# A change to a kernel

A Trainium2 kernel in Tile. Each change is traced through the code before it is run; then its result is given, and at the end why.

## The inputs

From the reference program:

~~~python
kernel_name = 'mk_seq_preln_d1_jaxref_r4_c6da50'
_drawn_inputs = setup_inputs
def setup_inputs(seed: int=0):
    np.random.seed(seed)
    _w = jnp.asarray
    def _L0_attn_setup():
        import jax, jax.numpy as jnp
        import numpy as np
        B, T, D = (4, 1024, 256)
        HD = 64
        H = D // HD
        C = 64
        key = jax.random.key(seed)
        k1, k2, k3 = jax.random.split(key, 3)
        out = jax.random.normal(k1, (B, T, D), jnp.float32)
        W_write = jax.random.normal(k2, (D, D), jnp.float32) * 0.03
        W_read = jax.random.normal(k3, (D, D), jnp.float32) * 0.03
        decay = jnp.full((H,), 4.6, jnp.float32)
        log_alpha = jnp.log(jnp.full((H,), 0.03, jnp.float32))
        return {'out': out, 'W_write': W_write, 'W_read': W_read, 'decay': decay, 'log_alpha': log_alpha}
    _L0_attn_in = _L0_attn_setup()
    def _L0_ffn_setup():
        import jax, jax.numpy as jnp
        import numpy as np
        NUM_EXPERTS = 8
        TOP_K = 2
        key = jax.random.key(seed)
        ks = jax.random.split(key, 6)
        B, S, D, F = (2, 512, 256, 1024)
        E = NUM_EXPERTS
        sd = 1.0 / np.sqrt(D)
        sf = 1.0 / np.sqrt(F)
        return {'x': jax.random.normal(ks[0], (B, S, D), dtype=jnp.float32), 'gate_w': jax.random.normal(ks[1], (E, D), dtype=jnp.float32) * sd, 'w1': jax.random.uniform(ks[2], (F, E, D), dtype=jnp.float32, minval=-sd, maxval=sd), 'b1': jax.random.uniform(ks[3], (E, F), dtype=jnp.float32, minval=-sd, maxval=sd), 'w2': jax.random.uniform(ks[4], (D, E, F), dtype=jnp.float32, minval=-sf, maxval=sf), 'b2': jax.random.uniform(ks[5], (E, D), dtype=jnp.float32, minval=-sf, maxval=sf)}
    _L0_ffn_in = _L0_ffn_setup()
    _d = {'L0_attn_out': _L0_attn_in['out'], 'L0_attn_W_write': _L0_attn_in['W_write'], 'L0_attn_W_read': _L0_attn_in['W_read'], 'L0_attn_decay': _L0_attn_in['decay'], 'L0_attn_log_alpha': _L0_attn_in['log_alpha'], 'L0_ffn_gate_w': _L0_ffn_in['gate_w'], 'L0_ffn_w1': _L0_ffn_in['w1'], 'L0_ffn_b1': _L0_ffn_in['b1'], 'L0_ffn_w2': _L0_ffn_in['w2'], 'L0_ffn_b2': _L0_ffn_in['b2']}
    _x0 = _d['L0_attn_out']
    _d['L0_attn_out'] = jax.random.normal(jax.random.fold_in(jax.random.key(seed), 1), (2, 2048, 256), dtype=_x0.dtype)
    del _x0
    return _d
def setup_inputs(seed=0):
    import zlib
    import numpy as np
    out = dict(_drawn_inputs(seed))
    spreads = {'L0_attn_decay': (4.599999904632568, 0.2), 'L0_attn_log_alpha': (-3.5065579414367676, 0.2)}
    factors = {'L0_ffn_b1': 8.0, 'L0_ffn_b2': 8.0}
    for name, (base, spread) in spreads.items():
        noise = np.random.default_rng([zlib.crc32(name.encode()), seed]).standard_normal(out[name].shape)
        drawn = base * np.exp(spread * noise) if base else spread * noise
        out[name] = jnp.asarray(drawn.astype(out[name].dtype))
    for name, factor in factors.items():
        out[name] = (out[name] * factor).astype(out[name].dtype)
    return out
~~~

## The kernel

This version passes the check below.

~~~python
from contextlib import ExitStack
import concourse.bass as bass
import concourse.tile as tile
from concourse import mybir
from concourse.ap import dram_disjoint_views
from concourse.bass import IndirectOffsetOnAxis, ds
from concourse.masks import make_identity
from concourse._compat import with_exitstack
F32 = mybir.dt.float32
I32 = mybir.dt.int32
AF = mybir.ActivationFunctionType
ALU = mybir.AluOpType
AX = mybir.AxisListType
PSUM = bass.MemoryType.PSUM
ENG = mybir.EngineType
P = 128
B, T, D = 2, 2048, 256
H, HD = 4, 64
E, F = 8, 1024
N = B * T
NC = T // P
G = 4
NG = N // (G * P)
FC = F // P
SB = 256
HB = SB // 2
RB = N + HB
ROW = D + E + 1
DUMMY = E * RB
EPS = 1e-5
def full_by(q):
    return max(0, -(-(2 * G * P * (q + 1) - E * (SB - 1)) // SB))
EARLY = [full_by(q) - (full_by(q - 1) if q else 0) for q in range(NG - 1)]
NEARLY = sum(EARLY)
NHALF = (2 * N + E * (HB - 1)) // HB - 2 * NEARLY
NDBL = (NHALF - E) // 2
NSGL = NHALF - 2 * NDBL
NMAX = NHALF // 2
NTILE = NEARLY + NDBL + NSGL
@with_exitstack
def block_kernel(
    ctx: ExitStack,
    tc: tile.TileContext,
    x: bass.AP,
    wwT: bass.AP,
    wrT: bass.AP,
    wr: bass.AP,
    decay: bass.AP,
    log_alpha: bass.AP,
    gateT: bass.AP,
    w1: bass.AP,
    b1: bass.AP,
    w2: bass.AP,
    b2: bass.AP,
    out: bass.AP,
    slots: bass.AP,
):
    nc = tc.nc
    keep = ctx.enter_context(tc.tile_pool(name="keep", bufs=1))
    grp = ctx.enter_context(tc.tile_pool(name="grp", bufs=2))
    chk = ctx.enter_context(tc.tile_pool(name="chk", bufs=2))
    sml = ctx.enter_context(tc.tile_pool(name="sml", bufs=2))
    tok = ctx.enter_context(tc.tile_pool(name="tok", bufs=3))
    ps_t = ctx.enter_context(tc.tile_pool(name="ps_t", bufs=1, space=PSUM))
    ps_m = ctx.enter_context(tc.tile_pool(name="ps_m", bufs=3, space=PSUM))
    ps_s = ctx.enter_context(tc.tile_pool(name="ps_s", bufs=1, space=PSUM))
    ps_y = ctx.enter_context(tc.tile_pool(name="ps_y", bufs=1, space=PSUM))
    def one(shape, dt, name):
        return keep.tile(shape, dt, name=name)
    w2_sb = one([P, E, FC * D], F32, "w2_sb")
    b1_sb = one([P, E, FC], F32, "b1_sb")
    def load_x(p):
        xin = chk.tile([P, B, D], F32, tag="xin", name=f"xin_{p}", bufs=3)
        nc.sync.dma_start(xin, x.rearrange("b t d -> t b d")[p * P : (p + 1) * P])
        return xin
    ctx.enter_context(tc.manual_schedule(engines={ENG.PE, ENG.DVE, ENG.Activation, ENG.Pool, ENG.SP}))
    wwg = one([P, 2, D + E], F32, "wwg")
    wrg = one([P, 2, D + E], F32, "wrg")
    dec = one([P, 6], F32, "dec")
    lal = one([P, 2], F32, "lal")
    wr_sb = chk.tile([P, 2, D], F32, tag="A", name="wr_sb")
    xins = {0: load_x(0)}
    nc.scalar.dma_start(dec, decay)
    nc.scalar.dma_start(lal, log_alpha)
    nc.sync.dma_start(wwg[:, :, :D], wwT.rearrange("(c p) o -> p c o", p=P))
    nc.scalar.dma_start(wwg[:, :, D:], gateT.rearrange("(c p) e -> p c e", p=P))
    xins[1] = load_x(1)
    nc.scalar.dma_start(wrg[:, :, :D], wrT.rearrange("(c p) o -> p c o", p=P))
    nc.scalar.dma_start(wr_sb, wr.rearrange("(c p) o -> p c o", p=P))
    def iota(t, pattern, base, step):
        nc.gpsimd.iota(t, pattern, base=base, channel_multiplier=step, allow_small_or_imprecise_dtypes=True)
        return t
    ident = one([P, P], F32, "ident")
    make_identity(nc, ident)
    expo = one([P, G], F32, "expo")
    nc.gpsimd.memset(expo, -0.5)
    age = iota(one([P, P], F32, "age"), [[1, P]], -1, -1)
    pos = iota(one([P, P], F32, "pos"), [[1, P]], 0, 0)
    left = iota(one([P, 1], F32, "left"), [[0, 1]], P - 1, -1)
    neg = one([P, 6], F32, "neg")
    nc.vector.tensor_scalar(neg, dec, -1.0, None, ALU.mult)
    mag = one([P, 6], F32, "mag")
    nc.vector.tensor_tensor(mag, dec, neg, ALU.max)
    lg = one([P, 6], F32, "lg")
    nc.scalar.activation(lg, mag, AF.Exp, scale=-1.0)
    alpha = one([P, 2], F32, "alpha")
    nc.scalar.activation(alpha, lal, AF.Exp)
    nc.vector.tensor_scalar(neg, neg, 0.0, None, ALU.max)
    nc.vector.tensor_scalar(age, age, 0.0, None, ALU.max)
    def decays():
        nc.vector.tensor_scalar(lg, lg, 1.0, None, ALU.add)
        nc.scalar.activation(lg, lg, AF.Ln)
        yield
        nc.vector.tensor_tensor(lg, lg, neg, ALU.add)
        nc.vector.tensor_scalar(lg, lg, -1.0, None, ALU.mult)
        nc.vector.tensor_scalar(g_w, lg[:, 0:H], left, None, ALU.mult)
        for h in range(H):
            nc.scalar.activation(dmask[:, h % 2, h // 2, :], age, AF.Exp, scale=lg[:, h : h + 1])
        dmask4 = dmask.rearrange("p j g c -> p (j g) c")
        nc.gpsimd.affine_select(
            out=dmask4, in_=dmask4, pattern=[[0, H], [1, P]], compare_op=ALU.is_gt,
            fill=0.0, base=0, channel_multiplier=-1,
        )
        nc.scalar.activation(g_w, g_w, AF.Exp)
        nc.scalar.activation(g_c, lg[:, 4:6], AF.Exp, scale=float(P))
        for hh in range(2):
            nc.scalar.activation(g_p[:, hh, :], pos, AF.Exp, scale=lg[:, 4 + hh : 5 + hh])
        yield
    dmask = one([P, 2, 2, P], F32, "dmask")
    g_p = one([P, 2, P], F32, "g_p")
    g_w = one([P, H], F32, "g_w")
    g_c = one([P, 2], F32, "g_c")
    ones = one([P, P], F32, "ones")
    before = one([P, P], F32, "before")
    state = [one([P, 2, P], F32, f"state_{b}") for b in range(B)]
    pcol = one([P, 1], F32, "pcol")
    ebase, e_of, rank_e = one([P, E], F32, "ebase"), one([P, E], F32, "e_of"), one([P, E], F32, "rank_e")
    carry, taken = one([P, E], F32, "carry"), one([P, E], F32, "taken")
    jj = one([P, NMAX], F32, "jj")
    token = one([P, NC, B], F32, "token")
    base_e = one([P, G, E], F32, "base_e")
    def setup_rest():
        nc.gpsimd.memset(ones, 1.0)
        for b in range(B):
            nc.gpsimd.memset(state[b], 0.0)
        iota(pcol, [[0, 1]], 0, 1)
        for half in range(SB // P):
            empty = one([P, ROW], F32, f"empty_{half}")
            nc.gpsimd.memset(empty, 0.0)
            nc.gpsimd.tensor_scalar(empty[:, ROW - 1 : ROW], pcol, float(N + half * P), None, ALU.add)
            nc.scalar.dma_start(slots[DUMMY + half * P : DUMMY + (half + 1) * P, :], empty)
            nc.scalar.dma_start(out[N + half * P : N + (half + 1) * P, :], empty[:, :D])
            empties.append(empty)
        nc.gpsimd.memset(before, 1.0)
        nc.gpsimd.affine_select(
            out=before, in_=before, pattern=[[1, P]], compare_op=ALU.is_gt,
            fill=0.0, base=0, channel_multiplier=-1,
        )
        iota(ebase, [[RB, E]], 0, 0)
        iota(e_of, [[1, E]], 0, 0)
        iota(rank_e, [[-1, E]], E, 0)
        nc.gpsimd.tensor_copy(carry, ebase)
        nc.gpsimd.tensor_copy(taken, ebase)
        iota(jj, [[1, NMAX]], 0, 0)
        iota(token, [[P, NC], [T, B]], 0, 1)
        nc.gpsimd.memset(base_e, 2.718281828459045)
        nc.scalar.dma_start(b1_sb, b1)
    empties = []
    slot_views = iter(dram_disjoint_views(slots, 2 * N // P + E + NTILE))
    out_views = iter(dram_disjoint_views(out, NC + 2 * NTILE))
    def behind(ins, names):
        for name in names:
            tc.add_manual_dep(
                ins.ins, name, mybir.DependencyInfo(mybir.DependencyClass.Sync, mybir.DependencyReason.DATA),
                reason="rows in DRAM",
            )
        names.clear()
    def wide(t, k):
        return t.unsqueeze(2).to_broadcast([P, t.shape[1], k])
    def by_e(t, n):
        return t.unsqueeze(1).to_broadcast([P, n, t.shape[1]])
    def rstd_of(var, n, name):
        ve = sml.tile([P, n], F32, tag=f"ve{n}", name=f"ve_{name}")
        nc.vector.tensor_scalar(ve, var, EPS, None, ALU.add)
        r = sml.tile([P, n], F32, tag=f"rstd{n}", name=f"rstd_{name}")
        nc.gpsimd.tensor_tensor(r, ve, expo[:, :n], ALU.pow)
        return ve, r
    def shift_of(mean, r, n, name):
        nm = sml.tile([P, n], F32, tag=f"shift{n}", name=f"shift_{name}")
        nc.vector.scalar_tensor_tensor(nm, mean, -1.0, r, ALU.mult, ALU.mult)
        return nm
    gsum = one([P, E], F32, "gsum")
    ys, wks, yTs, x1s, ups, stats2, rgs, wkgs = {}, {}, {}, {}, {}, {}, {}, {}
    landing = []
    def group_tiles(q):
        if q not in x1s:
            x1s[q] = grp.tile([P, G, D + E], F32, tag="x1", name=f"x1_{q}")
            stats2[q] = grp.tile([P, G, 2], F32, tag="mv2", name=f"mv2_{q}")
        return x1s[q], stats2[q]
    def norm_stats(p):
        xin = xins[p]
        st = sml.tile([P, B, 6], F32, tag="st", name=f"st_{p}")
        mv = sml.tile([P, B, 2], F32, tag="mv", name=f"mv_{p}", bufs=3)
        for b in range(B):
            nc.vector.bn_stats(st[:, b, :], xin[:, b, :])
            nc.vector.bn_aggr(mv[:, b, :], st[:, b, :])
        ups[p] = (mv, *rstd_of(mv[:, :, 1], B, f"a{p}"))
    def norm(p):
        q, at = p // 2, 2 * (p % 2)
        xin = xins.pop(p)
        mv, ve, rstd = ups[p]
        shift = shift_of(mv[:, :, 0], rstd, B, f"a{p}")
        y = chk.tile([P, B, D], F32, tag="y", name=f"y_{p}", bufs=3)
        for b in range(B):
            nc.vector.tensor_scalar(
                y[:, b, :], xin[:, b, :], rstd[:, b : b + 1], shift[:, b : b + 1], ALU.mult, ALU.add
            )
        wk = chk.tile([P, B, D], F32, tag="wk", name=f"wk_{p}")
        if p == 0:
            nc.gpsimd.memset(wk[0:1, :, :], 0.0)
        else:
            nc.sync.dma_start(wk[0:1, :, :], ys[p - 1][127:128, :, :])
        nc.sync.dma_start(wk[1:113, :, :], y[0:112, :, :])
        nc.sync.dma_start(wk[113:128, :, :], y[112:127, :, :])
        ys[p], wks[p] = y, wk
        if p + 2 < NC:
            xins[p + 2] = load_x(p + 2)
        up = sml.tile([P, B], F32, tag="up", name=f"up_{p}")
        nc.vector.tensor_scalar(up, rstd, 1.0, None, ALU.add)
        x1, _ = group_tiles(q)
        for b in range(B):
            nc.scalar.activation(
                x1[:, at + b, :D], xin[:, b, :], AF.Identity, bias=shift[:, b : b + 1], scale=up[:, b : b + 1]
            )
    def gate_parts(p):
        mv, ve, rstd = ups[p]
        std1 = sml.tile([P, B], F32, tag="std1", name=f"std1_{p}", bufs=3)
        nc.vector.tensor_tensor(std1, ve, rstd, ALU.mult)
        nc.vector.tensor_scalar(std1, std1, 1.0, None, ALU.add)
        mg = sml.tile([P, B, E], F32, tag="mg", name=f"mg_{p}", bufs=3)
        nc.vector.tensor_tensor(mg, wide(mv[:, :, 0], E), by_e(gsum, B), ALU.mult)
        ups[p] = (std1, mg)
    def transposes(p):
        yT = chk.tile([P, B, 2, P + 1], F32, tag="yT", name=f"yT_{p}")
        pt = ps_t.tile([P, B, 2, P], F32, tag="pt", name=f"pt_{p}")
        for b in range(B):
            for c in range(2):
                nc.tensor.transpose(pt[:, b, c, :], ys[p][:, b, c * P : (c + 1) * P], ident)
        if p == 0:
            nc.gpsimd.memset(yT[:, :, :, 0:1], 0.0)
            nc.vector.tensor_copy(yT[:, :, :, 1:], pt)
        else:
            nc.scalar.copy(yT[:, :, :, 0:1], yTs[p - 1][:, :, :, P : P + 1])
            nc.scalar.copy(yT[:, :, :, 1:], pt)
        yTs[p] = yT
    def scaled(p):
        easy = nc.gpsimd if p < 4 else nc.vector
        if p < NC - 1:
            wkg = chk.tile([P, B, H, HD], F32, tag="wkg", name=f"wkg_{p}", bufs=1)
            for b in range(B):
                easy.tensor_tensor(
                    wkg[:, b], wks[p][:, b, :].rearrange("p (h d) -> p h d", h=H),
                    g_w.unsqueeze(2).to_broadcast([P, H, HD]), ALU.mult,
                )
            wkgs[p] = wkg.rearrange("p b h d -> p b (h d)")
        if p:
            rg = chk.tile([P, B, 2, P], F32, tag="rg", name=f"rg_{p}", bufs=1)
            for b in range(B):
                easy.tensor_tensor(rg[:, b], yTs[p][:, b, :, 1:], g_p, ALU.mult)
            rgs[p] = rg
    def attention(p):
        q, at = p // 2, 2 * (p % 2)
        first, last = p == 0, p == NC - 1
        x1, mv2 = group_tiles(q)
        yT = yTs[p]
        vs, As, rdTs = {}, {}, {}
        for b in range(B):
            keys, now = yT[:, b, :, 0:P], yT[:, b, :, 1:]
            pv = ps_m.tile([P, D + E], F32, tag="pm", name=f"pv_{p}_{b}")
            for c in range(2):
                nc.tensor.matmul(pv, lhsT=now[:, c, :], rhs=wwg[:, c, :], start=(c == 0), stop=(c == 1))
            pS = ps_s.tile([P, 2, 512], F32, tag="pS", name=f"pS_{p}_{b}")
            for hh in range(2):
                for j in range(2):
                    r = slice(j * HD, (j + 1) * HD)
                    nc.tensor.matmul(
                        pS[:, j, hh * P : (hh + 1) * P], lhsT=keys[r, hh, :], rhs=now[r, hh, :],
                        start=True, stop=True,
                    )
            v = chk.tile([P, D + E], F32, tag="v", name=f"v_{p}_{b}")
            nc.scalar.copy(v, pv)
            A = chk.tile([P, 2, 2, P], F32, tag="A", name=f"A_{p}_{b}")
            nc.vector.tensor_tensor(
                A.rearrange("p j g c -> p j (g c)"), pS[:, :, : 2 * P],
                dmask.rearrange("p j g c -> p j (g c)"), ALU.mult,
            )
            vs[b], As[b] = v, A
            if b == 1 and not last:
                norm_stats(p + 1)
            yield
        for b in range(B):
            v, A = vs[b], As[b]
            pR = ps_m.tile([P, 2, P], F32, tag="pm", name=f"pR_{p}_{b}")
            for hh in range(2):
                if not first:
                    nc.tensor.matmul(
                        pR[:, hh, :], lhsT=state[b][:, hh, :], rhs=rgs[p][:, b, hh, :], start=True, stop=False,
                    )
                for j in range(2):
                    hs = slice((2 * hh + j) * HD, (2 * hh + j + 1) * HD)
                    nc.tensor.matmul(
                        pR[j * HD : (j + 1) * HD, hh, :], lhsT=v[:, hs], rhs=A[:, j, hh, :],
                        start=first, stop=True,
                    )
            rdT = chk.tile([P, 2, P], F32, tag="rdT", name=f"rdT_{p}_{b}")
            nc.scalar.copy(rdT, pR)
            rdTs[b] = rdT
            if b == 0 and not last:
                norm(p + 1)
            if not last:
                pW = ps_m.tile([P, 2, P], F32, tag="pm", name=f"pW_{p}_{b}")
                for hh in range(2):
                    nc.tensor.matmul(
                        pW[:, hh, :], lhsT=wkgs[p][:, b, hh * P : (hh + 1) * P], rhs=v[:, hh * P : (hh + 1) * P],
                        start=True, stop=True,
                    )
                for hh in range(2):
                    for j in range(2):
                        r = slice(j * HD, (j + 1) * HD)
                        nc.vector.scalar_tensor_tensor(
                            state[b][r, hh, r], state[b][r, hh, r], g_c[r, hh : hh + 1], pW[r, hh, r],
                            ALU.mult, ALU.add,
                        )
            yield
        if not last:
            transposes(p + 1)
        gate_parts(p)
        std1, mg = ups.pop(p)
        for b in range(B):
            nc.vector.scalar_tensor_tensor(
                x1[:, at + b, D:], vs[b][:, D:], std1[:, b : b + 1], mg[:, b, :], ALU.mult, ALU.add
            )
        yield
        st2 = sml.tile([P, B, 6], F32, tag="st2", name=f"st2_{p}")
        for b in range(B):
            pO = ps_m.tile([P, D + E], F32, tag="pm", name=f"pO_{p}_{b}")
            for c in range(2):
                nc.tensor.matmul(pO, lhsT=rdTs[b][:, c, :], rhs=wrg[:, c, :], start=(c == 0), stop=(c == 1))
            nc.vector.tensor_tensor(x1[:, at + b, :], x1[:, at + b, :], pO, ALU.add)
            nc.vector.bn_stats(st2[:, b, :], x1[:, at + b, :D])
            nc.vector.bn_aggr(mv2[:, at + b, :], st2[:, b, :])
            if b == B - 1:
                rows = next(out_views)[:N].rearrange("(b t) d -> t b d", b=B)
                landing.append(nc.sync.dma_start(rows[p * P : (p + 1) * P], x1[:, at : at + B, :D]).ins.name)
                if not last:
                    scaled(p + 1)
            yield
    filled = []
    def to_slots(index, rows):
        filled.append(
            nc.gpsimd.indirect_dma_start(
                out=next(slot_views), out_offset=IndirectOffsetOnAxis(ap=index, axis=0), in_=rows, in_offset=None,
            ).ins.name
        )
    def route(q):
        x1, mv2 = x1s[q], stats2[q]
        _, rstd2 = rstd_of(mv2[:, :, 1], G, f"b{q}")
        yield
        pay = grp.tile([P, G, ROW], F32, tag="pay", name=f"pay_{q}", bufs=1)
        def mat(name):
            return sml.tile([P, G, E], F32, tag=name, name=f"{name}_{q}")
        def col(name):
            return sml.tile([P, G], F32, tag=name, name=f"{name}_{q}")
        pL, pr, mx = mat("pL"), mat("pr"), col("mx")
        nc.vector.tensor_tensor(pL, wide(mv2[:, :, 0], E), by_e(gsum, G), ALU.mult)
        nc.vector.tensor_tensor(pL, x1[:, :, D:], pL, ALU.subtract)
        nc.vector.tensor_tensor(pL, pL, wide(rstd2, E), ALU.mult)
        nc.vector.tensor_reduce(mx, pL, AX.X, ALU.max)
        nc.vector.tensor_tensor(pr, pL, wide(mx, E), ALU.subtract)
        nc.gpsimd.tensor_tensor(pr, base_e, pr, ALU.pow)
        shift2 = shift_of(mv2[:, :, 0], rstd2, G, f"b{q}")
        yield
        eq, oh0, oh1, ohs, sm = mat("eq"), mat("oh0"), mat("oh1"), mat("ohs"), col("sm")
        def pick(src, oh):
            nc.vector.tensor_tensor(eq, src, wide(mx, E), ALU.is_equal)
            nc.vector.tensor_tensor(eq, eq, by_e(rank_e, G), ALU.mult)
            nc.vector.tensor_reduce(sm, eq, AX.X, ALU.max)
            nc.vector.tensor_tensor(oh, by_e(rank_e, G), wide(sm, E), ALU.is_equal)
        def payload(i):
            nc.scalar.activation(
                pay[:, i, 0:D], x1[:, i, :D], AF.Identity, bias=shift2[:, i : i + 1], scale=rstd2[:, i : i + 1]
            )
        payload(0)
        pick(pL, oh0)
        yield
        payload(1)
        nc.vector.scalar_tensor_tensor(ohs, oh0, -1e30, pL, ALU.mult, ALU.add)
        nc.vector.tensor_reduce(mx, ohs, AX.X, ALU.max)
        pick(ohs, oh1)
        nc.vector.tensor_tensor(ohs, oh0, oh1, ALU.add)
        yield
        payload(2)
        pK = ps_m.tile([P, 2, G * E], F32, tag="pm", name=f"pK_{q}")
        nc.tensor.matmul(pK[:, 0, :], lhsT=before, rhs=ohs.rearrange("p g e -> p (g e)"), start=True, stop=True)
        nc.tensor.matmul(pK[:, 1, :], lhsT=ones, rhs=ohs.rearrange("p g e -> p (g e)"), start=True, stop=True)
        cnt = sml.tile([P, 2, G * E], F32, tag="cnt", name=f"cnt_{q}")
        nc.vector.tensor_copy(cnt, pK)
        yield
        payload(3)
        for i in range(G):
            es = slice(i * E, (i + 1) * E)
            nc.vector.tensor_tensor(cnt[:, 0, es], cnt[:, 0, es], carry, ALU.add)
            nc.vector.tensor_tensor(carry, carry, cnt[:, 1, es], ALU.add)
            if i == 1:
                yield
        yield
        nc.vector.tensor_reduce(sm, pr, AX.X, ALU.add)
        nc.vector.reciprocal(sm, sm)
        nc.vector.tensor_tensor(pr, pr, wide(sm, E), ALU.mult)
        nc.vector.tensor_tensor(pay[:, :, D : D + E], pr, ohs, ALU.mult)
        nc.vector.tensor_copy(
            pay[:, :, ROW - 1 : ROW], token[:, 2 * q : 2 * q + 2, :].rearrange("p c b -> p (c b)").unsqueeze(2)
        )
        yield
        at = cnt[:, 0, :].rearrange("p (g e) -> p g e", e=E)
        slot_i = sml.tile([P, 2, G], I32, tag="slot_i", name=f"slot_i_{q}")
        for k, oh in enumerate((oh0, oh1)):
            nc.vector.tensor_tensor(oh, oh, at, ALU.mult)
            slot = sml.tile([P, G], F32, tag=f"slot{k}", name=f"slot_{q}_{k}")
            nc.vector.tensor_reduce(slot, oh, AX.X, ALU.add)
            nc.vector.tensor_copy(slot_i[:, k, :], slot)
            yield
            for i in range(G):
                to_slots(slot_i[:, k, i : i + 1], pay[:, i, :])
                if i % 2:
                    yield
        yield from dispatch(q) if q < NG - 1 else dispatch_rest()
    tiles = []
    def whole(n_f, n, name):
        upto = sml.tile([P, E], F32, tag="upto", name=f"upto_{name}")
        nc.vector.tensor_copy(upto[:, 0:1], n_f[:, 0:1])
        for e in range(1, E):
            nc.vector.tensor_tensor(upto[:, e : e + 1], upto[:, e - 1 : e], n_f[:, e : e + 1], ALU.add)
        yield
        origin = sml.tile([P, E], F32, tag="origin", name=f"origin_{name}")
        nc.vector.tensor_tensor(origin, upto, n_f, ALU.subtract)
        nc.vector.scalar_tensor_tensor(origin, origin, -float(SB), taken, ALU.mult, ALU.add)
        tmp = sml.tile([P, n, E], F32, tag=f"tmp{n}", name=f"tmp_{name}", bufs=1)
        pick = sml.tile([P, n, E], F32, tag=f"pick{n}", name=f"pick_{name}", bufs=1)
        nc.vector.tensor_tensor(tmp, wide(jj[:, :n], E), by_e(upto, n), ALU.is_ge)
        ef = sml.tile([P, n], F32, tag=f"ef{n}", name=f"ef_{name}", bufs=1)
        nc.vector.tensor_reduce(ef, tmp, AX.X, ALU.add)
        nc.vector.tensor_tensor(pick, wide(ef, E), by_e(e_of, n), ALU.is_equal)
        yield
        nc.vector.tensor_tensor(tmp, pick, by_e(origin, n), ALU.mult)
        row = sml.tile([P, n], F32, tag=f"row{n}", name=f"row_{name}", bufs=1)
        nc.vector.tensor_reduce(row, tmp, AX.X, ALU.add)
        nc.vector.scalar_tensor_tensor(row, jj[:, :n], float(SB), row, ALU.mult, ALU.add)
        return ef, row, pick
    def dispatch(q):
        n = EARLY[q]
        if not n:
            return
        n_i = sml.tile([P, E], I32, tag="n_i", name=f"n_i_{q}")
        n_f = sml.tile([P, E], F32, tag="n_f", name=f"n_f_{q}")
        nc.vector.tensor_tensor(n_i, carry, taken, ALU.subtract)
        nc.vector.tensor_scalar(n_i, n_i, SB.bit_length() - 1, None, ALU.logical_shift_right)
        nc.vector.tensor_copy(n_f, n_i)
        yield
        ef, row, pick = yield from whole(n_f, n, str(q))
        t_e = one([P, n], I32, f"t_e_{q}")
        t_row = one([P, n], I32, f"t_row_{q}")
        hot = one([P, n, E], F32, f"hot_{q}")
        nc.vector.tensor_copy(t_row, row)
        nc.vector.tensor_copy(t_e, ef)
        yield
        nc.vector.tensor_copy(hot, pick)
        got = sml.tile([P, E], F32, tag="got", name=f"got_{q}")
        nc.vector.tensor_reduce(got, pick.rearrange("p n e -> p e n"), AX.X, ALU.add)
        nc.vector.scalar_tensor_tensor(taken, got, float(SB), taken, ALU.mult, ALU.add)
        tiles.extend((t_e[0:1, j : j + 1], t_row[0:1, j : j + 1], hot[:, j, :], 2) for j in range(n))
    def dispatch_rest():
        gap_i = one([P, E], I32, "gap_i")
        nc.vector.tensor_scalar(gap_i, carry, pcol, None, ALU.add)
        n_i, odd_i = one([P, E], I32, "n_i"), one([P, E], I32, "odd_i")
        n_f, odd = one([P, E], F32, "n_f"), one([P, E], F32, "odd")
        nc.vector.tensor_tensor(n_i, carry, taken, ALU.subtract)
        nc.vector.tensor_scalar(n_i, n_i, HB - 1, None, ALU.add)
        nc.vector.tensor_scalar(n_i, n_i, HB.bit_length() - 1, None, ALU.logical_shift_right)
        for e in range(E):
            to_slots(gap_i[:, e : e + 1], empties[0])
        yield
        nc.vector.tensor_scalar(odd_i, n_i, 1, None, ALU.bitwise_and)
        nc.vector.tensor_scalar(n_i, n_i, 1, None, ALU.logical_shift_right)
        nc.vector.tensor_copy(odd, odd_i)
        nc.vector.tensor_copy(n_f, n_i)
        yield
        ef, row, _ = yield from whole(n_f, NMAX, "rest")
        act = one([P, NMAX], F32, "act")
        nc.vector.tensor_scalar(act, ef, float(E), None, ALU.is_lt)
        yield
        NX = 2 * (NMAX - NDBL)
        NL = E + NX
        l_e, l_row, l_act = one([P, NL], F32, "l_e"), one([P, NL], F32, "l_row"), one([P, NL], F32, "l_act")
        nc.vector.tensor_copy(l_e[:, :E], e_of)
        nc.vector.scalar_tensor_tensor(l_row[:, :E], n_f, float(SB), taken, ALU.mult, ALU.add)
        nc.vector.tensor_copy(l_act[:, :E], odd)
        for half in range(2):
            to = slice(E + half, NL, 2)
            nc.vector.tensor_copy(l_e[:, to], ef[:, NDBL:])
            nc.vector.tensor_scalar(l_row[:, to], row[:, NDBL:], float(half * HB), None, ALU.add)
            nc.vector.tensor_copy(l_act[:, to], act[:, NDBL:])
        yield
        rank = one([P, NL], F32, "rank")
        nc.vector.tensor_copy(rank[:, 0:1], l_act[:, 0:1])
        for k in range(1, NL):
            nc.vector.tensor_tensor(rank[:, k : k + 1], rank[:, k - 1 : k], l_act[:, k : k + 1], ALU.add)
            if k % 6 == 0:
                yield
        nc.vector.tensor_tensor(rank, rank, l_act, ALU.mult)
        yield
        tmp_s, pick_s = one([P, NSGL, NL], F32, "tmp_s"), one([P, NSGL, NL], F32, "pick_s")
        j1 = one([P, NSGL], F32, "j1")
        nc.vector.tensor_scalar(j1, jj[:, :NSGL], 1.0, None, ALU.add)
        nc.vector.tensor_tensor(pick_s, wide(j1, NL), by_e(rank, NSGL), ALU.is_equal)
        NT = NDBL + NSGL
        t_e, t_row, t_act = one([P, NT], F32, "t_e"), one([P, NT], F32, "t_row"), one([P, NT], F32, "t_act")
        nc.vector.tensor_copy(t_act[:, :NDBL], act[:, :NDBL])
        nc.vector.tensor_copy(t_row[:, :NDBL], row[:, :NDBL])
        nc.vector.tensor_scalar(t_e[:, :NDBL], ef[:, :NDBL], float(E - 1), None, ALU.min)
        nc.vector.tensor_reduce(t_act[:, NDBL:], pick_s, AX.X, ALU.add)
        yield
        nc.vector.tensor_tensor(tmp_s, pick_s, by_e(l_row, NSGL), ALU.mult)
        nc.vector.tensor_reduce(t_row[:, NDBL:], tmp_s, AX.X, ALU.add)
        nc.vector.tensor_tensor(tmp_s, pick_s, by_e(l_e, NSGL), ALU.mult)
        nc.vector.tensor_reduce(t_e[:, NDBL:], tmp_s, AX.X, ALU.add)
        yield
        nc.vector.scalar_tensor_tensor(t_row, t_row, -float(DUMMY), t_act, ALU.add, ALU.mult)
        tile_e, tile_row = one([P, NT], I32, "tile_e"), one([P, NT], I32, "tile_row")
        nc.vector.tensor_scalar(tile_row, t_row, float(DUMMY), None, ALU.add)
        nc.vector.tensor_copy(tile_e, t_e)
        hot = one([P, NT, E], F32, "hot")
        nc.vector.tensor_tensor(hot, wide(t_e, E), by_e(e_of, NT), ALU.is_equal)
        tiles.extend(
            (tile_e[0:1, j : j + 1], tile_row[0:1, j : j + 1], hot[:, j, :], 2 if j < NDBL else 1)
            for j in range(NT)
        )
    got, ready = {}, {}
    stream = {"asked": 0, "piece": 0}
    due = []
    added = []
    def load(src, engine, most):
        _, (value,) = nc.values_load_multi_w_load_instructions(
            src, [engine], min_val=0, max_val=most, bass_reorder=False
        )
        return value
    def ask(t):
        e_at, row_at, _, nh = tiles[t]
        r0, ev = load(row_at, ENG.SP, DUMMY), load(e_at, ENG.SP, E - 1)
        xg = tok.tile([P, nh, ROW], F32, tag="xg", name=f"xg_{t}")
        behind(
            nc.sync.dma_start(xg, next(slot_views)[ds(r0, nh * P), :].rearrange("(s p) r -> p s r", p=P)), filled
        )
        b2c = tok.tile([P, D], F32, tag="b2c", name=f"b2c_{t}")
        nc.sync.dma_start(b2c, b2[ds(ev, 1), :].to_broadcast([P, D]))
        w1c = tok.tile([P, 2, F], F32, tag="w1c", name=f"w1c_{t}")
        nc.sync.dma_start(
            w1c.rearrange("p c f -> p (c f)"), w1.rearrange("e p n -> (e p) n")[ds(ev * P, P), :]
        )
        got[t] = (xg, b2c, w1c)
    def ask_on(upto):
        while stream["asked"] < min(upto, len(tiles)):
            ask(stream["asked"])
            stream["asked"] += 1
    def prepare(t):
        e_at, _, hot, nh = tiles[t]
        xg, b2c, w1c = got.pop(t)
        px = ps_t.tile([P, 2, nh * P], F32, tag="pt", name=f"px_{t}")
        for c in range(2):
            for s in range(nh):
                nc.tensor.transpose(px[:, c, s * P : (s + 1) * P], xg[:, s, c * P : (c + 1) * P], ident)
        xT = tok.tile([P, 2, nh * P], F32, tag="xT", name=f"xT_{t}", bufs=2)
        nc.vector.tensor_copy(xT, px)
        yield
        ev = load(e_at, ENG.DVE, E - 1)
        b1c = tok.tile([P, FC], F32, tag="b1c", name=f"b1c_{t}")
        nc.vector.tensor_copy(b1c.unsqueeze(1), b1_sb[:, ds(ev, 1), :])
        w2c = tok.tile([P, FC, D], F32, tag="w2c", name=f"w2c_{t}", bufs=2)
        nc.vector.tensor_copy(
            w2c.rearrange("p c d -> p (c d)").unsqueeze(1), w2_sb[:, ds(ev, 1), :]
        )
        yield
        cw = tok.tile([P, nh, E], F32, tag="cw", name=f"cw_{t}", bufs=2)
        nc.vector.tensor_tensor(cw, xg[:, :, D : D + E], by_e(hot, nh), ALU.mult)
        wt = tok.tile([P, nh], F32, tag="wt", name=f"wt_{t}")
        nc.vector.tensor_reduce(wt, cw, AX.X, ALU.add)
        dest = tok.tile([P, nh], I32, tag="dest", name=f"dest_{t}", bufs=6)
        nc.vector.tensor_copy(dest.unsqueeze(2), xg[:, :, ROW - 1 : ROW])
        ready[t] = dict(nh=nh, xT=xT, b1c=b1c, w1c=w1c, w2c=w2c, wt=wt, dest=dest, b2c=b2c)
    coming = []
    def second(t, fc, hT):
        r = ready[t]
        nh = r["nh"]
        if fc == 0:
            r["py"] = ps_y.tile([P, 2, 2 * D], F32, tag="py", name=f"py_{t}")
        for s in range(nh):
            nc.tensor.matmul(
                r["py"][:, s, :D], lhsT=hT[:, s * P : (s + 1) * P], rhs=r["w2c"][:, fc, :],
                start=(fc == 0), stop=(fc == FC - 1),
            )
        if fc == FC - 1:
            yo = tok.tile([P, nh, D], F32, tag="yo", name=f"yo_{t}")
            nc.vector.tensor_tensor(
                yo, r["py"][:, :nh, :D], r["b2c"].unsqueeze(1).to_broadcast([P, nh, D]), ALU.add
            )
            earlier = landing + added
            landing.clear()
            added.clear()
            for s in range(nh):
                nc.vector.tensor_scalar(yo[:, s, :], yo[:, s, :], r["wt"][:, s : s + 1], None, ALU.mult)
                add = nc.gpsimd.indirect_dma_start(
                    out=next(out_views), out_offset=IndirectOffsetOnAxis(ap=r["dest"][:, s : s + 1], axis=0),
                    in_=yo[:, s, :], in_offset=None, compute_op=ALU.add,
                )
                behind(add, earlier)
                added.append(add.ins.name)
            del ready[t]
    def piece():
        t, fc = divmod(stream["piece"], FC)
        if t >= len(tiles):
            return False
        if t not in ready:
            ask_on(t + 1)
            if not coming:
                coming.append(prepare(t))
            for _ in coming.pop():
                pass
        if fc == 1:
            ask_on(t + 3)
        if fc >= 4 and t + 1 < len(tiles) and t + 1 not in ready:
            ask_on(t + 2)
            if not coming:
                coming.append(prepare(t + 1))
            if next(coming[0], True):
                coming.pop()
        r = ready[t]
        ph = ps_m.tile([P, r["nh"] * P], F32, tag="pm", name=f"ph_{t}_{fc}")
        for c in range(2):
            nc.tensor.matmul(
                ph, lhsT=r["w1c"][:, c, fc * P : (fc + 1) * P], rhs=r["xT"][:, c, :],
                start=(c == 0), stop=(c == 1),
            )
        hT = tok.tile([P, r["nh"] * P], F32, tag="hT", name=f"hT_{t}_{fc}", bufs=5)
        nc.scalar.activation(hT, ph, AF.Gelu_apprx_tanh, bias=r["b1c"][:, fc : fc + 1])
        due.append((t, fc, hT))
        while len(due) > (3 if fc == 2 else 2):
            second(*due.pop(0))
        stream["piece"] += 1
        return True
    start = decays()
    norm_stats(0)
    next(start)
    norm(0)
    transposes(0)
    next(start)
    setup_rest()
    for c in range(2):
        nc.vector.tensor_scalar(wrg[:, c, :D], wrg[:, c, :D], alpha[:, c : c + 1], None, ALU.mult)
    scaled(0)
    def gate_products():
        pg = ps_m.tile([P, 3, E], F32, tag="pm", name="pg")
        for m in range(2):
            for c in range(2):
                nc.tensor.matmul(
                    pg[:, m, :], lhsT=wr_sb[:, c, m * P : (m + 1) * P], rhs=wwg[:, c, D:], start=(c == 0), stop=(c == 1)
                )
        for c in range(2):
            nc.tensor.matmul(pg[:, 2, :], lhsT=ones, rhs=wwg[:, c, D:], start=(c == 0), stop=(c == 1))
        for m in range(2):
            nc.vector.tensor_scalar(wrg[:, m, D:], pg[:, m, :], alpha[:, m : m + 1], None, ALU.mult)
        nc.vector.tensor_copy(gsum, pg[:, 2, :])
    gate_products()
    STEPS = 7
    routing = []
    def advance(n):
        for _ in range(n):
            if routing and next(routing[0], routing) is routing:
                routing.pop()
    def pieces_by(p, k):
        g = (p - 3) * STEPS + k - 3
        spans = [EARLY[0]] + list(EARLY[1:])
        total, n = 0, 0.0
        for e in spans:
            share = min(max(g + 1, 0), 2 * STEPS) / (2 * STEPS)
            n += e * FC * share
            g -= 2 * STEPS
        return int(n)
    for p in range(NC):
        if p < E // 2:
            for e in range(2 * p, 2 * p + 2):
                nc.scalar.dma_start(w2_sb[:, e, :], w2[e])
        if p % 2 == 0 and p:
            routing.append(route(p // 2 - 1))
        for k, _ in enumerate(attention(p)):
            todo = pieces_by(p, k) - stream["piece"]
            if todo <= 0:
                advance(4)
            for _ in range(todo):
                piece()
                advance(2)
        if p % 2 == 0:
            advance(99)
        ask_on(stream["piece"] // FC + 2)
    routing.append(route(NG - 1))
    while piece():
        advance(2)
    advance(99)
    while piece():
        pass
    while due:
        second(*due.pop(0))
def kernel(
    L0_attn_out, L0_attn_W_write, L0_attn_W_read, L0_attn_decay, L0_attn_log_alpha,
    L0_ffn_gate_w, L0_ffn_w1, L0_ffn_b1, L0_ffn_w2, L0_ffn_b2,
):
    import numpy as np
    import concourse.bacc as bacc
    from concourse.bass_utils import run_bass_kernel_spmd
    def by_pair(a):
        return np.repeat(np.asarray(a).reshape(2, 2).T, HD, axis=0)
    decay = np.asarray(L0_attn_decay)
    w1 = np.asarray(L0_ffn_w1).transpose(1, 2, 0).reshape(E, 2, P, F).transpose(0, 2, 1, 3)
    w2 = np.asarray(L0_ffn_w2).transpose(1, 2, 0).reshape(E, FC, P, D).transpose(0, 2, 1, 3)
    ins = {
        "x": L0_attn_out,
        "wwT": np.asarray(L0_attn_W_write).T,
        "wrT": np.asarray(L0_attn_W_read).T,
        "wr": L0_attn_W_read,
        "decay": np.concatenate([np.broadcast_to(decay, (P, H)), by_pair(decay)], axis=1),
        "log_alpha": by_pair(L0_attn_log_alpha),
        "gateT": np.asarray(L0_ffn_gate_w).T,
        "w1": w1.reshape(E, P, 2 * F),
        "b1": np.asarray(L0_ffn_b1).reshape(E, FC, P).transpose(2, 0, 1),
        "w2": w2.reshape(E, P, FC * D),
        "b2": L0_ffn_b2,
    }
    nc = bacc.Bacc("TRN2", target_bir_lowering=False, num_devices=1)
    arrays, args = {}, []
    for name, a in ins.items():
        a = np.ascontiguousarray(a)
        arrays[f"in_{name}"] = a
        args.append(nc.dram_tensor(f"in_{name}", a.shape, mybir.dt.from_np(a.dtype), kind="ExternalInput").ap())
    out = nc.dram_tensor("out_0", (N + SB, D), F32, kind="ExternalOutput").ap()
    slots = nc.dram_tensor("slots", (DUMMY + SB, ROW), F32, kind="Internal").ap()
    with tile.TileContext(nc) as tc:
        block_kernel(tc, *args, out, slots)
    r = run_bass_kernel_spmd(nc, [arrays], core_ids=[0])
    return r.results[0]["out_0"][:N].reshape(B, T, D)
~~~

## The check

Each version is built for the chip and then run in the instruction-level simulator with its race detector on. The run must end, and the outputs must be finite and agree with the reference within bounds. A version can fail by a data race, a semaphore race, a deadlock, NaN or inf, wrong values, a read of memory that it has not written, or a refusal by the build. The simulator fills memory that was never written with NaN and refuses most reads of bytes that still belong to an earlier tile. Tile gives a tile its slot at its first write; tiles of one tag take their slots in the order in which the code first writes them, while other ready work may be reordered; a deadlock over slots is found when the kernel is built. The race detector takes semaphore waits and drains, with what follows from them, as order. Queue order serves between TensorE's matmuls and transposes, except in the row-tile case below; on another engine it does not order a compute instruction's write after an earlier compute instruction's read, whatever the distance. It also counts as data races, when nothing orders them, two engines on one PSUM bank and 32-partition quadrant, reads included; two matmuls from different row tiles of one tiling mode into one bank and quadrant; and two Pool instructions in which different Q7 cores both read or both write the same 16 partitions, the cores being counted from each operand's start partition. A wait on an engine's compute instruction covers its earlier compute instructions. Most reads of SBUF or PSUM bytes last written under another tensor's name are refused, padding included.

## Change 1, to the kernel above

~~~diff
--- before.py
+++ after.py
@@ -191,6 +191,9 @@
         return nm
     gsum = one([P, E], F32, "gsum")
     ys, wks, yTs, x1s, ups, stats2, rgs, wkgs = {}, {}, {}, {}, {}, {}, {}, {}
+    shifts, decayed = {}, {}
+    EASY = 6
+    mark = {}
     landing = []
     def group_tiles(q):
         if q not in x1s:
@@ -206,15 +209,19 @@
             nc.vector.bn_aggr(mv[:, b, :], st[:, b, :])
         ups[p] = (mv, *rstd_of(mv[:, :, 1], B, f"a{p}"))
     def norm(p):
-        q, at = p // 2, 2 * (p % 2)
-        xin = xins.pop(p)
+        xin = xins[p]
         mv, ve, rstd = ups[p]
         shift = shift_of(mv[:, :, 0], rstd, B, f"a{p}")
         y = chk.tile([P, B, D], F32, tag="y", name=f"y_{p}", bufs=3)
         for b in range(B):
-            nc.vector.tensor_scalar(
-                y[:, b, :], xin[:, b, :], rstd[:, b : b + 1], shift[:, b : b + 1], ALU.mult, ALU.add
-            )
+            if 0 < p < EASY:
+                nc.scalar.activation(
+                    y[:, b, :], xin[:, b, :], AF.Identity, bias=shift[:, b : b + 1], scale=rstd[:, b : b + 1]
+                )
+            else:
+                nc.vector.tensor_scalar(
+                    y[:, b, :], xin[:, b, :], rstd[:, b : b + 1], shift[:, b : b + 1], ALU.mult, ALU.add
+                )
         wk = chk.tile([P, B, D], F32, tag="wk", name=f"wk_{p}")
         if p == 0:
             nc.gpsimd.memset(wk[0:1, :, :], 0.0)
@@ -227,6 +234,10 @@
             xins[p + 2] = load_x(p + 2)
         up = sml.tile([P, B], F32, tag="up", name=f"up_{p}")
         nc.vector.tensor_scalar(up, rstd, 1.0, None, ALU.add)
+        shifts[p] = (shift, up)
+    def sums(p):
+        q, at = p // 2, 2 * (p % 2)
+        xin, (shift, up) = xins.pop(p), shifts.pop(p)
         x1, _ = group_tiles(q)
         for b in range(B):
             nc.scalar.activation(
@@ -254,7 +265,7 @@
             nc.scalar.copy(yT[:, :, :, 1:], pt)
         yTs[p] = yT
     def scaled(p):
-        easy = nc.gpsimd if p < 4 else nc.vector
+        easy = nc.gpsimd if p < EASY else nc.vector
         if p < NC - 1:
             wkg = chk.tile([P, B, H, HD], F32, tag="wkg", name=f"wkg_{p}", bufs=1)
             for b in range(B):
@@ -266,12 +277,25 @@
         if p:
             rg = chk.tile([P, B, 2, P], F32, tag="rg", name=f"rg_{p}", bufs=1)
             for b in range(B):
-                easy.tensor_tensor(rg[:, b], yTs[p][:, b, :, 1:], g_p, ALU.mult)
+                nc.vector.tensor_tensor(rg[:, b], yTs[p][:, b, :, 1:], g_p, ALU.mult)
             rgs[p] = rg
+    def second_stats(p):
+        q, at = p // 2, 2 * (p % 2)
+        x1, mv2 = group_tiles(q)
+        st2 = sml.tile([P, B, 6], F32, tag="st2", name=f"st2_{p}")
+        for b in range(B):
+            nc.vector.bn_stats(st2[:, b, :], x1[:, at + b, :D])
+            nc.vector.bn_aggr(mv2[:, at + b, :], st2[:, b, :])
+    def decay_state():
+        for b in range(B):
+            decayed[b] = chk.tile([P, 2, P], F32, tag=f"decayed_{b}", name="decayed", bufs=1)
+            nc.gpsimd.tensor_tensor(
+                decayed[b], state[b], g_c.unsqueeze(2).to_broadcast([P, 2, P]), ALU.mult
+            )
     def attention(p):
         q, at = p // 2, 2 * (p % 2)
         first, last = p == 0, p == NC - 1
-        x1, mv2 = group_tiles(q)
+        x1, _ = group_tiles(q)
         yT = yTs[p]
         vs, As, rdTs = {}, {}, {}
         for b in range(B):
@@ -288,15 +312,19 @@
                         start=True, stop=True,
                     )
             v = chk.tile([P, D + E], F32, tag="v", name=f"v_{p}_{b}")
-            nc.scalar.copy(v, pv)
+            mark[0] = nc.scalar.copy(v, pv).ins.name
             A = chk.tile([P, 2, 2, P], F32, tag="A", name=f"A_{p}_{b}")
             nc.vector.tensor_tensor(
                 A.rearrange("p j g c -> p j (g c)"), pS[:, :, : 2 * P],
                 dmask.rearrange("p j g c -> p j (g c)"), ALU.mult,
             )
             vs[b], As[b] = v, A
-            if b == 1 and not last:
-                norm_stats(p + 1)
+            if b == 1:
+                if not first:
+                    second_stats(p - 1)
+                if not last:
+                    norm_stats(p + 1)
+                    decay_state()
             yield
         for b in range(B):
             v, A = vs[b], As[b]
@@ -313,7 +341,7 @@
                         start=first, stop=True,
                     )
             rdT = chk.tile([P, 2, P], F32, tag="rdT", name=f"rdT_{p}_{b}")
-            nc.scalar.copy(rdT, pR)
+            mark[0] = nc.scalar.copy(rdT, pR).ins.name
             rdTs[b] = rdT
             if b == 0 and not last:
                 norm(p + 1)
@@ -324,16 +352,14 @@
                         pW[:, hh, :], lhsT=wkgs[p][:, b, hh * P : (hh + 1) * P], rhs=v[:, hh * P : (hh + 1) * P],
                         start=True, stop=True,
                     )
-                for hh in range(2):
-                    for j in range(2):
-                        r = slice(j * HD, (j + 1) * HD)
-                        nc.vector.scalar_tensor_tensor(
-                            state[b][r, hh, r], state[b][r, hh, r], g_c[r, hh : hh + 1], pW[r, hh, r],
-                            ALU.mult, ALU.add,
-                        )
+                for j in range(2):
+                    r = slice(j * HD, (j + 1) * HD)
+                    nc.vector.tensor_tensor(state[b][r, :, r], decayed[b][r, :, r], pW[r, :, r], ALU.add)
             yield
         if not last:
             transposes(p + 1)
+            sums(p + 1)
+            scaled(p + 1)
         gate_parts(p)
         std1, mg = ups.pop(p)
         for b in range(B):
@@ -341,28 +367,26 @@
                 x1[:, at + b, D:], vs[b][:, D:], std1[:, b : b + 1], mg[:, b, :], ALU.mult, ALU.add
             )
         yield
-        st2 = sml.tile([P, B, 6], F32, tag="st2", name=f"st2_{p}")
         for b in range(B):
             pO = ps_m.tile([P, D + E], F32, tag="pm", name=f"pO_{p}_{b}")
             for c in range(2):
                 nc.tensor.matmul(pO, lhsT=rdTs[b][:, c, :], rhs=wrg[:, c, :], start=(c == 0), stop=(c == 1))
             nc.vector.tensor_tensor(x1[:, at + b, :], x1[:, at + b, :], pO, ALU.add)
-            nc.vector.bn_stats(st2[:, b, :], x1[:, at + b, :D])
-            nc.vector.bn_aggr(mv2[:, at + b, :], st2[:, b, :])
             if b == B - 1:
                 rows = next(out_views)[:N].rearrange("(b t) d -> t b d", b=B)
                 landing.append(nc.sync.dma_start(rows[p * P : (p + 1) * P], x1[:, at : at + B, :D]).ins.name)
-                if not last:
-                    scaled(p + 1)
             yield
+        if last:
+            second_stats(p)
     filled = []
     def to_slots(index, rows):
-        filled.append(
-            nc.gpsimd.indirect_dma_start(
-                out=next(slot_views), out_offset=IndirectOffsetOnAxis(ap=index, axis=0), in_=rows, in_offset=None,
-            ).ins.name
-        )
+        put = nc.gpsimd.indirect_dma_start(
+            out=next(slot_views), out_offset=IndirectOffsetOnAxis(ap=index, axis=0), in_=rows, in_offset=None,
+        )
+        behind(put, [mark[0]])
+        filled.append(put.ins.name)
     def route(q):
+        easy = nc.gpsimd if 2 * q + 3 < EASY else nc.vector
         x1, mv2 = x1s[q], stats2[q]
         _, rstd2 = rstd_of(mv2[:, :, 1], G, f"b{q}")
         yield
@@ -372,13 +396,16 @@
         def col(name):
             return sml.tile([P, G], F32, tag=name, name=f"{name}_{q}")
         pL, pr, mx = mat("pL"), mat("pr"), col("mx")
-        nc.vector.tensor_tensor(pL, wide(mv2[:, :, 0], E), by_e(gsum, G), ALU.mult)
-        nc.vector.tensor_tensor(pL, x1[:, :, D:], pL, ALU.subtract)
-        nc.vector.tensor_tensor(pL, pL, wide(rstd2, E), ALU.mult)
+        easy.tensor_tensor(pL, wide(mv2[:, :, 0], E), by_e(gsum, G), ALU.mult)
+        easy.tensor_tensor(pL, x1[:, :, D:], pL, ALU.subtract)
+        easy.tensor_tensor(pL, pL, wide(rstd2, E), ALU.mult)
         nc.vector.tensor_reduce(mx, pL, AX.X, ALU.max)
-        nc.vector.tensor_tensor(pr, pL, wide(mx, E), ALU.subtract)
-        nc.gpsimd.tensor_tensor(pr, base_e, pr, ALU.pow)
+        easy.tensor_tensor(pr, pL, wide(mx, E), ALU.subtract)
         shift2 = shift_of(mv2[:, :, 0], rstd2, G, f"b{q}")
+        if easy is nc.gpsimd:
+            nc.scalar.activation(pr, pr, AF.Exp)
+        else:
+            nc.gpsimd.tensor_tensor(pr[:, : G // 2], base_e[:, : G // 2], pr[:, : G // 2], ALU.pow)
         yield
         eq, oh0, oh1, ohs, sm = mat("eq"), mat("oh0"), mat("oh1"), mat("ohs"), col("sm")
         def pick(src, oh):
@@ -400,17 +427,24 @@
         nc.vector.tensor_tensor(ohs, oh0, oh1, ALU.add)
         yield
         payload(2)
+        yield
+        payload(3)
+        nc.vector.tensor_copy(
+            pay[:, :, ROW - 1 : ROW], token[:, 2 * q : 2 * q + 2, :].rearrange("p c b -> p (c b)").unsqueeze(2)
+        )
+        if easy is nc.vector:
+            nc.gpsimd.tensor_tensor(pr[:, G // 2 :], base_e[:, G // 2 :], pr[:, G // 2 :], ALU.pow)
+        yield
         pK = ps_m.tile([P, 2, G * E], F32, tag="pm", name=f"pK_{q}")
         nc.tensor.matmul(pK[:, 0, :], lhsT=before, rhs=ohs.rearrange("p g e -> p (g e)"), start=True, stop=True)
         nc.tensor.matmul(pK[:, 1, :], lhsT=ones, rhs=ohs.rearrange("p g e -> p (g e)"), start=True, stop=True)
         cnt = sml.tile([P, 2, G * E], F32, tag="cnt", name=f"cnt_{q}")
         nc.vector.tensor_copy(cnt, pK)
         yield
-        payload(3)
         for i in range(G):
             es = slice(i * E, (i + 1) * E)
-            nc.vector.tensor_tensor(cnt[:, 0, es], cnt[:, 0, es], carry, ALU.add)
-            nc.vector.tensor_tensor(carry, carry, cnt[:, 1, es], ALU.add)
+            easy.tensor_tensor(cnt[:, 0, es], cnt[:, 0, es], carry, ALU.add)
+            easy.tensor_tensor(carry, carry, cnt[:, 1, es], ALU.add)
             if i == 1:
                 yield
         yield
@@ -418,9 +452,6 @@
         nc.vector.reciprocal(sm, sm)
         nc.vector.tensor_tensor(pr, pr, wide(sm, E), ALU.mult)
         nc.vector.tensor_tensor(pay[:, :, D : D + E], pr, ohs, ALU.mult)
-        nc.vector.tensor_copy(
-            pay[:, :, ROW - 1 : ROW], token[:, 2 * q : 2 * q + 2, :].rearrange("p c b -> p (c b)").unsqueeze(2)
-        )
         yield
         at = cnt[:, 0, :].rearrange("p (g e) -> p g e", e=E)
         slot_i = sml.tile([P, 2, G], I32, tag="slot_i", name=f"slot_i_{q}")
@@ -430,11 +461,14 @@
             nc.vector.tensor_reduce(slot, oh, AX.X, ALU.add)
             nc.vector.tensor_copy(slot_i[:, k, :], slot)
             yield
+        numbers = dispatch(q) if q < NG - 1 else dispatch_rest()
+        for k in range(2):
             for i in range(G):
                 to_slots(slot_i[:, k, i : i + 1], pay[:, i, :])
-                if i % 2:
+                yield
+                if next(numbers, numbers) is not numbers:
                     yield
-        yield from dispatch(q) if q < NG - 1 else dispatch_rest()
+        yield from numbers
     tiles = []
     def whole(n_f, n, name):
         upto = sml.tile([P, E], F32, tag="upto", name=f"upto_{name}")
@@ -481,14 +515,15 @@
         tiles.extend((t_e[0:1, j : j + 1], t_row[0:1, j : j + 1], hot[:, j, :], 2) for j in range(n))
     def dispatch_rest():
         gap_i = one([P, E], I32, "gap_i")
-        nc.vector.tensor_scalar(gap_i, carry, pcol, None, ALU.add)
+        nc.vector.tensor_copy(gap_i, carry)
         n_i, odd_i = one([P, E], I32, "n_i"), one([P, E], I32, "odd_i")
         n_f, odd = one([P, E], F32, "n_f"), one([P, E], F32, "odd")
         nc.vector.tensor_tensor(n_i, carry, taken, ALU.subtract)
         nc.vector.tensor_scalar(n_i, n_i, HB - 1, None, ALU.add)
         nc.vector.tensor_scalar(n_i, n_i, HB.bit_length() - 1, None, ALU.logical_shift_right)
         for e in range(E):
-            to_slots(gap_i[:, e : e + 1], empties[0])
+            at = load(gap_i[0:1, e : e + 1], ENG.SP, DUMMY - P)
+            filled.append(nc.sync.dma_start(next(slot_views)[ds(at, P), :], empties[0]).ins.name)
         yield
         nc.vector.tensor_scalar(odd_i, n_i, 1, None, ALU.bitwise_and)
         nc.vector.tensor_scalar(n_i, n_i, 1, None, ALU.logical_shift_right)
@@ -651,7 +686,7 @@
                 start=(c == 0), stop=(c == 1),
             )
         hT = tok.tile([P, r["nh"] * P], F32, tag="hT", name=f"hT_{t}_{fc}", bufs=5)
-        nc.scalar.activation(hT, ph, AF.Gelu_apprx_tanh, bias=r["b1c"][:, fc : fc + 1])
+        mark[0] = nc.scalar.activation(hT, ph, AF.Gelu_apprx_tanh, bias=r["b1c"][:, fc : fc + 1]).ins.name
         due.append((t, fc, hT))
         while len(due) > (3 if fc == 2 else 2):
             second(*due.pop(0))
@@ -663,6 +698,7 @@
     norm(0)
     transposes(0)
     next(start)
+    sums(0)
     setup_rest()
     for c in range(2):
         nc.vector.tensor_scalar(wrg[:, c, :D], wrg[:, c, :D], alpha[:, c : c + 1], None, ALU.mult)
@@ -679,7 +715,6 @@
         for m in range(2):
             nc.vector.tensor_scalar(wrg[:, m, D:], pg[:, m, :], alpha[:, m : m + 1], None, ALU.mult)
         nc.vector.tensor_copy(gsum, pg[:, 2, :])
-    gate_products()
     STEPS = 7
     routing = []
     def advance(n):
@@ -702,8 +737,10 @@
         if p % 2 == 0 and p:
             routing.append(route(p // 2 - 1))
         for k, _ in enumerate(attention(p)):
+            if p == 0 and k == 1:
+                gate_products()
             todo = pieces_by(p, k) - stream["piece"]
-            if todo <= 0:
+            if todo <= 0 or p < EASY:
                 advance(4)
             for _ in range(todo):
                 piece()
~~~

### Trace

1. The diff, hunk by hunk.
 - New dicts `shifts`, `decayed`, `mark`, and `EASY = 6`.
 - `norm` uses ScalarE for `y` when `0 < p < 6`. The `x1` write moves into a new `sums(p)`, with `shift`/`up` kept in `shifts`.
 - `scaled` uses Pool for p < 6, but `rg` always on VectorE.
 - New `second_stats(p)` writes `mv2[:, at + b, :]`. New `decay_state` writes tags `decayed_0/1` on Pool.
 - `attention` runs `second_stats(p - 1)` and `decay_state()` at b == 1 of its first loop. The state update becomes two adds. `sums` and `scaled` move after `transposes`, and stats leave the last loop.
 - `to_slots` gains a dependency on `mark[0]`.
 - `route` moves work to Pool/ScalarE, reorders its pK step and interleaves its scatters with `dispatch`.
 - `dispatch_rest` clears gaps by plain SP DMAs at a loaded row.
 - `gate_products` moves to p = 0, k = 1, and `advance(4)` also runs for every step with p < 6.

2. `norm`/`sums`. `xin` is now read by `y` in `norm` and by `x1` in `sums`, so `xins[p]` stays until `xins.pop(p)`. Tag `xin` has three buffers. During `norm(p + 1)`, `load_x(p + 3)` asks for the slot of `xin_p`. `sums(p)` was issued in `attention(p - 1)`, or before the loop for p = 0, so its reader precedes. The `shift2` tag has two buffers: `shift_a{p+1}` is read by `sums(p + 1)` before `shift_a{p+2}` is written. This closes.

3. State. `decay_state` multiplies all of `state[b]`, shape [128, 2, 128], by `g_c` broadcast to [128, 2, 128]. Both are SBUF, legal for Pool. `setup_rest` zeroes `state` first on Pool. The update then adds `decayed[b][r, :, r]` and `pW[r, :, r]`, both [64, 2, 64], with just one PSUM input. Off-diagonal blocks stay zero. The product is taken at k = 1 of `attention(p)`, before that attention's own update. The value is unchanged. The repeated name "decayed" is no worse than tiles created in a loop under one variable name.

4. `gate_products`. Could the late use of `wr_sb` deadlock? `wr_sb` shares tag A (two buffers) with `A_0_0` and `A_0_1`. `A_0_1` is first written on VectorE at b == 1, while the `pg` matmuls that read `wr_sb` are issued after that yield. So the `A_0_1` write waits for TensorE to finish `pg`. TensorE's order is pv_0_0, pS_0_0, pv_0_1, pS_0_1, pg, pR_0_0. `pg` needs the third `pm` slot (pv_0_0 and pv_0_1 hold two), `wr_sb`, `wwg` and `ones`, none of which depends on `A_0_1`. pS_0_1 needs only `A_0_0`. No cycle follows. `gsum` is first read by `gate_parts(0)`, after k = 3, so it is written in time.

5. `second_stats`, the moved producer. Before, `mv2[:, at + b, :]` was written in the last loop of `attention(p)`. Now it is written in `attention(p + 1)`, under
 `if b == 1:` / `if not first:` / `second_stats(p - 1)`.
 The first loop yields at the end of each b, so b = 0 yields as k = 0 and b = 1 as k = 1. Columns of group 0:
 - p = 0, at = 0: columns 0 and 1, written in `attention(1)` before k = 1.
 - p = 1, at = 2: columns 2 and 3, written in `attention(2)` between the yields k = 0 and k = 1.

6. Who reads them? `route(q)` begins with `rstd_of(mv2[:, :, 1], G, f"b{q}")`, over all four columns. Does anything hold route 0 back until k = 1 of p = 2? The main loop has
 `if p % 2 == 0 and p: routing.append(route(p // 2 - 1))`
 ahead of `for k, _ in enumerate(attention(p))`. At p = 2, route(0) is queued. At k = 0, `pieces_by(2, 0)` has g = (2 - 3)·7 + 0 - 3 = -10, so share is 0 and the result is 0; `stream["piece"]` is 0 and `todo` is 0. The test `if todo <= 0 or p < EASY` holds twice over, so `advance(4)` runs.

7. The first `next` on route(0) emits `nc.vector.tensor_scalar(ve, var, EPS, ...)` on `mv2_0[:, 0:4, 1]`. Columns 2 and 3 have no writer yet: `second_stats(1)` is emitted only when `attention(2)` resumes. Tile's dependency comes from access history, so the later `bn_aggr` becomes a write after this read, not its source. VectorE is also under `manual_schedule`, and both are VectorE instructions in that order. `mv2_0` is the first tile of its tag, so its bytes hold the fill of never-written memory. The second `next` also reads `wide(mv2[:, :, 0], E)`.

8. Does a middle group differ? At p = 4, k = 0, `p < EASY` again forces `advance(4)` before `second_stats(3)`. `mv2_1` is the second buffer, also fresh. At p = 14, k = 0, `advance` runs too, either through the `todo <= 0` branch or as `advance(2)` after a piece. The last group is safe: `second_stats(p)` under `if last` precedes `routing.append(route(NG - 1))`.

9. Remaining places. In `dispatch_rest`, `carry` holds the first free row of an expert; `DUMMY - P` bounds it, and 128 rows from it stay within RB = N + 128 rows per expert. `empties[0]` was written long before; an SP DMA with a register row is legal. `dispatch` interleaved with scatters is safe for `cnt`, as both slot columns are computed before `numbers` starts. The Pool power halves cover `pr` columns 0:2 and 2:4 before its sum. `mark[0]` names an already emitted ScalarE instruction. No further fault.

10. Forecast. The fault met first is in `route(0)`, emitted at p = 2, k = 0: it reads columns 2 and 3 of `mv2_0`, whose only writer is emitted after that yield. It is certain on every schedule. NaN would follow into `rstd2`, but the unwritten read comes first.

Verdict before the run: it reads memory that it has not written, or goes out of bounds (chance of passing: 4 in 100).

### Result

The version read memory that it had not written, or went out of bounds.

~~~text
RuntimeError: Attempt to read data for sbuf tensor mv2_0_188 (id: 53) accessed memory that's partially uninitialized
~~~

## Trying a fix

Steps 5 to 7 found this fault: `mv2_0_188` in the message is group 0's `mv2_0`, read by `route(0)` at p = 2, k = 0. The repair queues each route of the `p` loop at k = 1, after `second_stats(p - 1)`, and keeps the statistics where the change put them.

~~~diff
--- before.py
+++ after.py
@@ -735,9 +735,9 @@
             for e in range(2 * p, 2 * p + 2):
                 nc.scalar.dma_start(w2_sb[:, e, :], w2[e])
-        if p % 2 == 0 and p:
-            routing.append(route(p // 2 - 1))
         for k, _ in enumerate(attention(p)):
             if p == 0 and k == 1:
                 gate_products()
+            if p % 2 == 0 and p and k == 1:
+                routing.append(route(p // 2 - 1))
             todo = pieces_by(p, k) - stream["piece"]
             if todo <= 0 or p < EASY:
~~~

At k = 1 all four columns of `mv2` have emitted writers, for every group routed in the loop, and `advance(99)` still ends each of these routes within its p. The new risk is timing: `dispatch` extends `tiles` before the last two scatters. At p = 8 the only call that could ask too far, `ask_on(6)`, comes at k = 3 after 12 route steps, ahead of the extension at step 22. A second fault hidden by the first remains possible. Chance of passing: 81 in 100.

The patched version passed the check.

The run confirms the new order in the simulator; the patched version was not run on a chip. It cures the fault and keeps the change's moves, giving up only the route's head start at k = 0. No run tested `dispatch`'s place among the scatters alone: it extends `tiles` before the last three scatters, not the last two as the try says; the first of the three is issued in that same step. `ask_on` stays clear by step counts only, so holding the extension until after them would be sturdier.

## Why change 1 failed

The deciding rule, from the message and the code's order, is that most reads of SBUF or PSUM, VectorE's here included, need every byte they cover to have been written earlier under that tile's name. Before the change, `bn_aggr` stood in the last loop of `attention(p)`, so all four columns were written before `route` was appended. A chip would be harmed (not run): leftover bytes would serve as mean and variance of two of the group's four columns and corrupt their gate logits.

The trace in hindsight. The verdict was right, and by the right cause: steps 5 to 7 decided it and hold. Recounted, g = -10, share 0 and `todo` 0 at p = 2 stand.

In step 3, "no worse than tiles created in a loop" closes the repeated name "decayed" on a guess about the builder. The patched version leaves that name in place and passes, which settles the doubt for this check. It likewise bears out step 4 on `wr_sb` and `A_0_1`, and step 9 on the gap stores. Step 8's early reads at later even p are moved by the same patch; no run reached them.

Step 9 calls the interleaved `dispatch` safe for `cnt` but does not ask whether a tile could be loaded before the group's last scatters. The pass shows no such load here.

To carry over. When a change moves a producer to a later point in a generator, find the yield after which it is emitted and check that no interleaved consumer of its output is advanced to its read at that yield or an earlier one.
